# A change to a kernel

A Trainium2 kernel in raw Bass. Each change is traced through the code before it is run; then its result is given, and at the end why.

## The inputs

From the reference program:

~~~python
kernel_name = 'mk_prb_d4_jaxref_r8_d00b11'
~~~

The reference program's inputs, by name, type and shape:

~~~text
L0_attn_x: float32 [1, 1024, 256]
L0_attn_Wqd: float32 [256, 64]
L0_attn_Wqu: float32 [64, 256]
L0_attn_Wqr: float32 [64, 1024]
L0_attn_Wkvd: float32 [256, 64]
L0_attn_Wku: float32 [64, 256]
L0_attn_Wvu: float32 [64, 256]
L0_attn_Wkr: float32 [256, 64]
L0_attn_Wo: float32 [256, 256]
L0_ffn_W_gate: float32 [16, 256]
L0_ffn_W_qkv: float32 [768, 256]
L1_attn_Ws: float32 [256, 32]
L1_attn_Wa: float32 [256, 32]
L1_attn_Wo: float32 [256, 256]
L1_attn_bo: float32 [256]
L1_ffn_SU_ug: float32 [256]
L1_ffn_SU_dp: float32 [1024]
L1_ffn_Wscale_ug: float32 [2048]
L1_ffn_Wscale_dp: float32 [256]
L1_ffn_W_up: float32 [1024, 256]
L1_ffn_W_gate: float32 [1024, 256]
L1_ffn_W_down: float32 [256, 1024]
L2_attn_w_qkv: float32 [768, 256]
L2_attn_w_out: float32 [256, 256]
L2_ffn_gate_w: float32 [8, 256]
L2_ffn_w_gate: float32 [8, 128, 256]
L2_ffn_w_up: float32 [8, 128, 256]
L2_ffn_w_down: float32 [8, 256, 128]
L2_ffn_sh_gate: float32 [256, 256]
L2_ffn_sh_up: float32 [256, 256]
L2_ffn_sh_down: float32 [256, 256]
L2_ffn_se_gate_w: float32 [1, 256]
L3_attn_Wq: float32 [256, 256]
L3_attn_bq: float32 [256]
L3_attn_Wk: float32 [256, 256]
L3_attn_bk: float32 [256]
L3_attn_Wv: float32 [256, 256]
L3_attn_bv: float32 [256]
L3_attn_Wg: float32 [256, 256]
L3_attn_bg: float32 [256]
L3_ffn_w1: float32 [704, 256]
L3_ffn_w2: float32 [704, 256]
L3_ffn_w3: float32 [256, 704]
~~~

## The kernel

This version passes the check below. Parts that the changes do not touch are left out, as marked.

~~~python
from contextlib import ExitStack
import numpy as np
import concourse.bass as bass
from concourse import mybir
F32, F32R, BF16 = mybir.dt.float32, mybir.dt.float32r, mybir.dt.bfloat16
ALU = mybir.AluOpType
ACT = mybir.ActivationFunctionType
AX = mybir.AxisListType.X
P = 128
T, D = 1024, 256
NT, DC = T // P, D // P
HALF = 512
H, HD, RD, LAT = 16, 16, 64, 64
GH = 4
NG = H // GH
HV, VW = HD + 1, 32
RANK = 32
INTER, E, F3 = 1024, 8, 704
FC = INTER // P
# ... lines 20 to 24 left out
STACK = len(Q_PARTS) * HD
MLA = RD + HD
MLA_ONE = RD + 3 * HD
# ... lines 28 to 31 left out
        for part in range(1 + (j >= NT // 2)):
# ... lines 33 to 70 left out
READ, EXPONENTIAL = (368, 2.5), (400, 2)
MASKED, HANDOVER, SHORT = 1900, 480, 600
class Pace:
# ... lines 74 to 78 left out
    def unit(self, columns, width, reads=1):
# ... lines 80 to 88 left out
def points_of(groups, i, kt):
    heads = GH if kt < NT // 2 else GH // 2
# ... lines 91 to 152 left out
    through, n = {}, 0
    for name, count in names:
        n += count
        through[name] = n
    return through
def build(nc, ins, out):
    with ExitStack() as ctx:
# ... lines 160 to 164 left out
        def over(base, name, shape, at=0):
            return nc.alloc_sbuf_tensor_at(name, shape, F32R, offset=offset[base] + 4 * at)
        def sem(name):
            return ctx.enter_context(nc.semaphore(name))
# ... lines 169 to 177 left out
        Kg = sb("Kg", [P, T], BF16)
# ... lines 179 to 181 left out
        OT = sb("OT", [P, T])
        WA = sb("WA", [P, 7186])
        WB = sb("WB", [P, 4352])
        identf = sb("identf", [P, P])
# ... lines 186 to 206 left out
        head = sb("head", [P, GH])
# ... lines 208 to 230 left out
        psA = ctx.enter_context(nc.psum_tensor("psA", [P, 2, 2 * HALF], F32))
# ... lines 232 to 243 left out
        part = carve(WA)
# ... lines 245 to 250 left out
        part = carve(WA)
        w_qkv2, w_o2 = part(DC, 3 * D), part(DC, D)
# ... lines 253 to 257 left out
        part = carve(WB)
        w_up, w_dn, ws_dp = part(DC, INTER), part(FC, D), part(D)
        part = carve(Ks[:, 4 * T:])
        w_gt, h256, w_o1, w_sa = part(DC, INTER), part(DC, D), part(DC, D), part(DC, 2 * RANK)
        bo1 = part(D)
        part = carve(WB)
        w31, w32, w33 = part(DC, F3), part(DC, F3), part(F3C, D)
        part = carve(W3q)
# ... lines 266 to 269 left out
        lat = OT
# ... lines 271 to 277 left out
        def slot(t, n, rows=P, base=0):
            return t[base:base + rows, n * T:(n + 1) * T]
        def split_place(u):
            if u < 2:
                b = (Pr[:, 6 * T:6 * T + 3 * HALF], WA[:, w_qkv0_at:w_qkv0_at + 3 * HALF])[u]
                return (slot(Pr, 2), xnT[:, 1, :])[u], b.bitcast(BF16).rearrange("p (s t) -> p s t", s=3)
            if u == 6:
                flat = gate[:].rearrange("p c t -> p (c t)")
                return OT[:], flat[:, 0:3 * HALF].bitcast(BF16).rearrange("p (s t) -> p s t", s=3)
# ... lines 287 to 292 stand in the diff
            if p < 2:
                return slot(Pr, p), slot(Pr, 4 + p)
            return slot(WB, p % 2), slot(WB, 2) if p % 2 == 0 else slot(Qs, 7) if p == 3 else xnT[:, 0, :]
        key_stack = WA[:, 6784:6784 + NT * (STACK + 2) // 2].bitcast(BF16).rearrange("p (j s) -> p j s", j=NT)
        def masked_keys(h):
            return fT[:].rearrange("p c t -> p (c t)").bitcast(BF16)[:, h * T:(h + 1) * T]
        def tile_cols(j):
            return slice(j * P, (j + 1) * P)
        def gate_filled(m):
            return A["gate2 first"] - 1 + m if m < 2 else A["oT2"] + m - 1
# ... lines 303 to 306 left out
        def piece_sources(m):
            c = tile_cols(m % E)
# ... lines 309 to 315 left out
        d_q2 = dram("d_q2", (3, D, T), BF16)
        d_k2 = dram("d_k2", (3, D, T), BF16)
# ... lines 318 to 355 left out
        A = numbered(
# ... lines 357 to 419 left out
        consts_in, w0_in, w1_in, w2_in, w3_in, moe_in, w1b_in, w3m_in = (
            sem(n) for n in ("consts_in", "w0_in", "w1_in", "w2_in", "w3_in", "moe_in", "w1b_in", "w3m_in"))
        a_filled, a_drained, d_filled, d_drained = (
            sem(n) for n in ("a_filled", "a_drained", "d_filled", "d_drained"))
# ... lines 424 to 433 left out
        ident_in, w0b_in = sem("ident_in"), sem("w0b_in")
# ... lines 435 to 444 left out
        split_done, late_split_done = sem("split_done"), sem("late_split_done")
        split_stored = [sem(f"split_stored{n}") for n in range(3)]
        mla_in, rest_in = ([sem(f"{s}{n}") for n in range(2)] for s in ("mla_in", "rest_in"))
# ... lines 448 to 453 stand in the diff
        se_args, se_ready, comb_ready, comb_out = (
            sem(n) for n in ("se_args", "se_ready", "comb_ready", "comb_out"))
        comb_in = [sem(f"comb_in{e}") for e in range(E)]
# ... lines 457 to 464 left out
        N_CONSTS, N_W0, N_W0B, N_W1, N_W1B, N_W2, N_W3, N_W3M, N_MOE = 7, 7, 3, 4, 5, 7, 5, 4, 1
        block = ctx.enter_context(nc.Block())
        @block.sync
        def _(sp):
            def load(dst, src, s):
                sp.dma_start(dst, src).then_inc(s, 16)
# ... lines 471 to 490 left out
            def nope_store(u, part):
                load((d_qn, d_kn)[u // 2][part, tile_cols(u % 2), :], nope_place(u)[part], nope_stored)
            def rope_store(p, part):
                load(d_qr[part, tile_cols(p), :], rope_place(p)[1 - part], rope_stored)
# ... lines 495 to 499 left out
            halves = [slice(half * HALF, (half + 1) * HALF) for half in range(2)]
            nope_high = ((Qr, RD, HD, d_qn[0]), (Kr, RD, HD, d_kn[0]))
            nope_rest = ((Qr, RD + HD, HD, d_qn[0]), (Qr, RD + 2 * HD, HD, d_qn[1]),
                         (Kr, RD + HD, HD, d_kn[1]), (Kr, RD + 2 * HD, HD, d_kn[0]))
            def load_high(i, half):
                load_mla(i, halves[half], ((Qr, 0, RD, d_qr[0]), *nope_high), mla_in[half])
            def load_rest(i, half):
                load_mla(i, halves[half], (*nope_rest, (Qr2, 0, RD, d_qr[0]), (Qr2, RD, RD, d_qr[1])), rest_in[half])
            def load_stack(i):
# ... lines 509 to 518 stand in the diff
                    load(Ks[:].bitcast(BF16)[STACK:STACK + 1, o:o + GH * T], ins["c_ones4b"].bitcast(BF16), s)
            def place_nope(u, part, heads, row, s):
                t = (Qr, Kr)[u // 2]
                for h in heads:
                    load(slot(t, h, HD, row).bitcast(F32), nope_place(u)[part][h * HD:(h + 1) * HD, :], s)
            sp.wait_ge(v_cleared, 3)
            load(Kr[MLA_ONE:MLA_ONE + 1, 0:GH * T].bitcast(F32), onesf[0:GH * T // P, :], kr_in)
            sp.wait_ge(nope_cut, 1)
            place_nope(0, 0, (0, 1), RD, first_in[0])
            sp.wait_ge(nope_cut, 2)
            place_nope(2, 0, (0, 1), RD, first_in[0])
            sp.wait_ge(kr_ready, 1)
# ... lines 531 to 535 left out
            place_nope(0, 0, range(GH), RD + HD, first_rest_in)
            place_nope(2, 0, range(GH), RD + 2 * HD, first_rest_in)
            sp.wait_ge(nope_low, 1)
            place_nope(0, 1, range(GH), RD + 2 * HD, first_rest_in)
            sp.wait_ge(nope_low, 2)
            place_nope(2, 1, range(GH), RD + HD, first_rest_in)
            for p in range(2):
                sp.wait_ge(rope_low, p + 1)
                for k in range(2):
                    load(slot(Qr2, 2 * p + k, RD, RD).bitcast(F32), rope_place(p)[0][k * RD:(k + 1) * RD, :], first_rest_in)
            def store_rotated(p):
                sp.wait_ge(rope_high, p + 1)
                rope_store(p, 0)
                sp.wait_ge(rope_low, p + 1)
# ... lines 550 to 553 left out
            sp.wait_ge(split_done, 1)
            load(d_gq[:, tile_cols(0), :].rearrange("s d t -> d s t"), split_place(0)[1], split_stored[0])
            for u in (1, 3):
                sp.wait_ge(nope_low, 2 + u // 2 + 1)
                for part in range(2):
                    nope_store(u, part)
            sp.wait_ge(nope_stored, 16 * 8)
            sp.wait_ge(split_stored[0], 16)
            load_stack(1)
            for i in GROUPS[0]:
                if i == 1:
                    sp.wait_ge(split_done, 2)
                    load(d_gq[:, tile_cols(1), :].rearrange("s d t -> d s t"), split_place(1)[1], split_stored[1])
                if is_mla(i) and i < 2 * NG - 2:
                    store_rotated(i + 2)
                    store_rotated(i + 3)
                    sp.wait_ge(rope_stored, 16 * 2 * (i + 2))
                    if i == 0:
                        load_stack(3)
                    sp.wait_ge(a_filled, scored(i, NT // 2 - 1))
                    load_high(i + 2, 0)
                    sp.wait_ge(a_filled, A[f"att{i}"])
# ... lines 576 to 578 left out
                if i in (1, 3):
                    sp.wait_ge(a_filled, A[f"att{i}"])
                    sp.wait_ge(split_stored[1], 16)
# ... lines 582 to 587 left out
                if i == 2 * NG - 2:
                    sp.wait_ge(a_filled, A[f"att{i}"])
# ... lines 590 to 594 left out
            sp.wait_ge(d_drained, DU[f"o{2 * NG - 1}"])
            load(w_qkv2, tiles("Wqkv2T"), w2_in)
            load(w_o2, tiles("Wo2T"), w2_in)
            load(w_rt2, tiles("Wrt2T"), w2_in)
            load(w_eg, tiles("WegT"), w2_in)
            load(w_eu, tiles("WeuT"), w2_in)
            load(w_sg, tiles("WsgT"), w2_in)
            load(w_sd, tiles("WsdT"), w2_in)
            sp.wait_ge(d_drained, DU["mrowL1"])
            load(Q1[3 * RANK:3 * RANK + 1, :].bitcast(F32), mrow[0:NT, :], mrow_in)
            sp.wait_ge(d_drained, DU["down1"])
            load(w31, tiles("w31T"), w3_in)
            load(w32, tiles("w32T"), w3_in)
            full = F3 // P
# ... lines 609 to 621 stand in the diff
                    sp.wait_ge(split_stored[1], 16 * 2)
                    load_stack(GROUPS[2][0])
                if u == 2:
                    load_stack(GROUPS[2][1])
            sp.wait_ge(split_stored[0], 16 * 3)
            sp.wait_ge(split_stored[2], 16)
            sp.wait_ge(a_filled, A["v2"] + GH)
            load_stack(GROUPS[2][2])
            load_stack(GROUPS[2][3])
            sp.wait_ge(a_drained, A["cT"])
            load(d_cb, seT, comb_out)
            sp.wait_ge(comb_out, 16)
            sp.wait_ge(pv_done, NT * (LAST + 1) - 1)
            for e in range(E // 2):
                load(slot(Pr, e), d_cb[e:e + 1, :].broadcast_to([P, T]), comb_in[e])
            sp.wait_ge(pv_done, NT * (LAST + 1))
            for e in range(E // 2, E):
                load(slot(Pr, e), d_cb[e:e + 1, :].broadcast_to([P, T]), comb_in[e])
            sp.wait_ge(d_drained, DU[f"o{LAST}"])
# ... lines 641 to 643 left out
            sp.wait_ge(d_filled, DU["gsum"] + 2 * 4)
            load(w_ed, ins["WedT"].rearrange("(e p) n -> p e n", p=P), moe_in)
            for u in range(NT // 2):
                sp.wait_ge(d_drained, DU["down3"] - NT // 2 + u + 1)
                load(out.rearrange("(j p) d -> p j d", p=P)[:, 2 * u:2 * u + 2, :], x[:, 2 * u:2 * u + 2, :], stored)
            sp.wait_ge(stored, 16 * NT // 2)
        @block.gpsimd
        def _(pool):
            steps = [0]
            def link(instr):
                steps[0] += 1
                instr.then_inc(pool_step, 1)
                pool.wait_ge(pool_step, steps[0])
            def clear_values():
                link(pool.memset(Vh[:], 0.0))
                for j in range(NT):
# ... lines 660 to 670 stand in the diff
            pool.memset(onesf[:], 1.0).then_inc(v_cleared, 1)
            pool.wait_ge(w0_in, 16 * N_W0)
            h2 = RD // 2
# ... lines 674 to 680 left out
            pool.tensor_tensor(wq_low[:], WA[:, 2 * DC * P:2 * DC * P + 2 * T], wq_high[:],
                               ALU.subtract).then_inc(q_parts_ready, 1)
            pool.wait_ge(kr_ready, 1)
            pool.tensor_tensor(Kr2[0:RD, :], kr, slot(Kr, 0, RD).bitcast(F32), ALU.subtract).then_inc(kr_ready, 1)
            def rope_add(p):
                pool.wait_ge(d_drained, DU[f"rope{p}"])
                v, b = rope_place(p)
                pool.tensor_tensor(v, v, b, ALU.add).then_inc(rope_sum, 1)
            def rope_rest(p):
                pool.wait_ge(rope_high, p + 1)
                v, b = rope_place(p)
                pool.tensor_tensor(v.bitcast(F32R), v, b, ALU.subtract).then_inc(rope_low, 1)
            def nope_rest(u):
                pool.wait_ge(a_drained, A[f"nope{u}"])
                high_part, v = nope_place(u)
                pool.tensor_tensor(v.bitcast(F32R), v, high_part, ALU.subtract).then_inc(nope_low, 1)
# ... lines 697 to 701 left out
            def split_step(u, k, done=split_done):
                v, b = split_place(u)
                if k == 0:
                    link(pool.tensor_copy(b[:, 0], v))
                elif k == 1:
                    link(pool.tensor_tensor(v, v, b[:, 0], ALU.subtract))
                elif k == 2:
                    link(pool.tensor_copy(b[:, 1], v))
                else:
                    pool.tensor_tensor(b[:, 2], v, b[:, 1], ALU.subtract).then_inc(done, 1)
            def split(u, filled, done=split_done):
                pool.wait_ge(a_drained, filled)
                for k in range(4):
                    split_step(u, k, done)
# ... lines 716 to 718 left out
            def mask_exponentials(i, kt):
# ... lines 720 to 722 left out
                pool.affine_select(out=block_, in_=block_, pattern=[[0, GH], [1, P]], compare_op=ALU.is_ge, fill=0.0,
                                   base=0, channel_multiplier=-1).then_inc(masked, 1)
            STEPS_AT = (0, 4, 8, 12, 13, 14, 14, 14, 14)
            steps_1 = [(s, q, op) for s in range(3) for q in range(0, FC, 2 << s) for op in (ALU.add, ALU.subtract)]
            def butterfly(s, q, op):
# ... lines 728 to 730 left out
                done = pool.tensor_tensor(b[:, lo if op == ALU.add else hi], a[:, lo], a[:, hi], op)
# ... lines 732 to 752 left out
            def weights_low(cut, low, w, high_part):
                pool.wait_ge(cut, 1)
                for c in range(DC):
                    pool.tensor_tensor(low[:, c, :], w[:, c, :], high_part[:, c, :], ALU.subtract).then_inc(low1_ready, 1)
# ... lines 757 to 759 left out
            pool.tensor_tensor(Q1[RANK:2 * RANK, :], qk1[0:RANK, :], Q1[0:RANK, :], ALU.subtract).then_inc(q1_low, 1)
            pool.wait_ge(q1_low, 1)
            weights_low(gt_cut, gt_low, w_gt, gt_high)
            for c in range(DC):
                pool.wait_ge(xh_cut, c + 1)
                pool.tensor_tensor(xh_low[:, c, :], fT[:, c, :], xh_high[:, c, :], ALU.subtract).then_inc(xh_split, 1)
            pool.wait_ge(dn_cut, 2)
# ... lines 767 to 776 stand in the diff
                    op = pool.tensor_tensor(low, w, high_part, ALU.subtract)
                op.then_inc(piece_split, 1)
            for i in GROUPS[2]:
                for kt in range(NT):
# ... lines 781 to 791 left out
            pool.tensor_tensor(ed_low[:, 0:E // 2], w_ed[:, 0:E // 2], ed_high[0][:], ALU.subtract).then_inc(ed_split, 1)
            pool.wait_ge(w3m_cut, 1)
            pool.wait_ge(hid2_split, E)
            pool.tensor_tensor(w3m_low[:], w3m, w3m_high[:], ALU.subtract).then_inc(w3m_split, 1)
# ... lines 796 to 800 left out
        def _(act):
            n = [0]
            def take():
                n[0] += 1
                act.wait_ge(a_filled, n[0])
                return psA[:, (n[0] - 1) % 2, :]
            def copy_units(dsts):
                for dst in dsts:
                    src = take()
                    act.activation(dst, src[0:dst.shape[0], :] if len(dst.shape) == 2 else src, ACT.Copy).then_inc(a_drained, 1)
            def copy_half(dst, half):
                src = take().rearrange("p (c t) -> p c t", c=DC)
                act.activation(dst[:, :, half * HALF:(half + 1) * HALF], src, ACT.Copy).then_inc(a_drained, 1)
# ... lines 814 to 832 left out
            def attention(groups):
                for i in groups:
                    for kt in range(NT):
# ... lines 836 to 840 left out
                        if (i, kt) == (LAST, 1):
                            act.wait_ge(se_args, 1)
                            act.activation(sig3[:], lr[:, 9, 0:3 * NT].rearrange("p (j s) -> p j s", s=3), ACT.Exp,
                                           scale=-1.0).then_inc(se_ready, 1)
# ... lines 845 to 851 left out
                        if kt < NT // 2:
                            for h in range(GH):
                                src = take()
                                act.activation(place[:, h, q0:T], src[:, q0:T], ACT.Exp,
                                               scale=score_scale(i)).then_inc(a_drained, 1)
                        else:
                            for h in range(0, GH, 2):
                                src = take().rearrange("p (h t) -> p h t", h=2)
                                act.activation(place[:, h:h + 2, q0:T], src[:, :, q0 - HALF:HALF], ACT.Exp,
                                               scale=score_scale(i)).then_inc(a_drained, 1)
# ... lines 862 to 916 left out
            act.activation(lat_parts[0:LAT, :], src[0:LAT, :], ACT.Copy).then_inc(a_drained, 1)
            src = take()
            act.activation(nope_place(0)[0].bitcast(F32R), src, ACT.Copy).then_inc(nope_cut, 1)
            act.activation(nope_place(0)[1], src, ACT.Copy).then_inc(a_drained, 1)
            act.wait_ge(kr_sum, 1)
            act.activation(slot(Kr, 0, RD), kr, ACT.Copy)
            act.activation(slot(Kr, 1, RD), kr, ACT.Copy).then_inc(kr_ready, 1)
            src = take()
            act.activation(nope_place(2)[0].bitcast(F32R), src, ACT.Copy).then_inc(nope_cut, 1)
            rope_cut(0)
            act.activation(nope_place(2)[1], src, ACT.Copy).then_inc(a_drained, 1)
            rope_cut(1)
            for item in PRE0:
                if item == ("nope", 1) or item == ("nope", 3):
                    nope(item[1])
                elif item[0] == "qr2":
                    act.wait_ge(rope_placed, 2)
                    act.activation(Qr2[0:RD, :], Qr[0:RD, 0:GH * T].bitcast(F32), ACT.Copy).then_inc(qr2_ready, 1)
                elif item[0] == "gq":
                    copy_units([split_place(item[1])[0]])
                elif item[0] == "router":
                    act.activation(rt[:, 0, :], take()[:, 0:NT * H], ACT.Copy).then_inc(a_drained, 1)
# ... lines 939 to 946 left out
            act.activation(up_high[:], w_up, ACT.Copy).then_inc(up_cut, 1)
            def first_values(u):
                src = take().rearrange("p (j d) -> p j d", d=D)
                act.activation(V1[:, 4 * u:4 * u + 4, 0:D], src, ACT.Copy).then_inc(a_drained, 1)
            act.wait_ge(pv_done, NT * 2 * NG)
            act.activation(OT[:, HALF:T], psO[:, HALF:T], ACT.Copy).then_inc(o_drained, 1)
# ... lines 953 to 959 left out
            act.activation(Q1[0:RANK, :], q, ACT.Copy).then_inc(q1_ready, 1)
            act.wait_ge(k1_ready, 1)
            act.activation(Q1[2 * RANK:3 * RANK, :], q, ACT.Copy).then_inc(a_drained, 1)
            first_values(1)
            act.wait_ge(w1b_in, 16 * N_W1B)
            act.activation(gt_high[:], w_gt, ACT.Copy).then_inc(gt_cut, 1)
            act.activation(gam[:, 0:1], ln[:, 1, 0:1], ACT.Exp)
            def cut_transformed(c):
                act.wait_ge(a_drained, A["xh"] - DC + c + 1)
                act.activation(xh_high[:, c, :], fT[:, c, :], ACT.Copy).then_inc(xh_cut, 1)
            copy_units([fT[:, c, :] for c in range(DC)])
            for kt in range(NT):
                src = take()
                act.activation(slot(Pr, kt)[:, kt * P:T], src[:, kt * P:T], ACT.Exp,
                               scale=float(1.0 / np.sqrt(RANK))).then_inc(a_drained, 1)
            for c in range(DC):
                cut_transformed(c)
            def cut_hidden(m):
                act.wait_ge(d_drained, DU["pv1"] + 2 * (m + 1))
                act.activation(hid1_high[:, m, :], slot(Qs, m), ACT.Copy).then_inc(hid1_cut, 1)
            for m in range(FC):
# ... lines 981 to 983 left out
                act.activation(gate[:, m % 2, :], src, ACT.Silu,
                               scale=su[:, DC + 2 * FC + m:DC + 2 * FC + m + 1]).then_inc(a_drained, 1)
                if m >= 2:
                    cut_hidden(m - 2)
                else:
                    act.wait_ge(d_filled, DU["pv1"])
                    half = slice(m * FC // 2, (m + 1) * FC // 2)
# ... lines 991 to 1007 stand in the diff
            maxima_row(GROUPS[2][0])
            attention(GROUPS[2])
            for m in range(E + DC):
# ... lines 1011 to 1019 left out
                if DC <= m <= E:
                    act.activation(hid2_high[:, m - DC, :], slot(Qs, m - DC), ACT.Copy).then_inc(hid2_cut, 1)
                if m == E:
                    act.wait_ge(d_drained, DU["gsum"] + 2 * E)
                    act.activation(hid2_high[:, E - 1, :], slot(Qs, E - 1), ACT.Copy).then_inc(hid2_cut, 1)
                if m == E - 1:
                    act.wait_ge(moe_in, 16 * N_MOE)
                    for half in range(2):
                        act.activation(ed_high[half][:], w_ed[:, half * E // 2:(half + 1) * E // 2],
                                       ACT.Copy).then_inc(ed_cut, 1)
            act.wait_ge(w3m_in, 16 * N_W3M)
            act.wait_ge(d_filled, DU["up2"])
            act.activation(w3m_high[:], w3m, ACT.Copy).then_inc(w3m_cut, 1)
            for half, pieces in ((0, (0, 1, 2)), (1, (3,))):
                std(chosen=pieces)
                src = take().rearrange("p (c t) -> p c t", c=DC)
                act.activation(xn_high[:, :, half * HALF:(half + 1) * HALF], src, ACT.Copy).then_inc(high3_ready, 1)
# ... lines 1037 to 1043 left out
            def cut(m):
                act.wait_ge(d_drained, DU["q3"] + 2 * (m + 1))
                r = f3_rows(m)
                act.activation(slot(hid_high, HIGH_PLACES[m], r), slot(Ks, m, r), ACT.Copy).then_inc(hid_cut, 1)
# ... lines 1048 to 1058 left out
        def _(dve):
# ... lines 1060 to 1065 left out
            def link(instr):
                steps[0] += 1
                instr.then_inc(dve_step, 1)
                dve.wait_ge(dve_step, steps[0])
# ... lines 1070 to 1079 left out
            def norm(tiles=(0, NT)):
# ... lines 1081 to 1084 left out
                dve.tensor_scalar(ln[:, 0, s], mv[:, s, 1], EPS_LN, None, ALU.add).then_inc(ln_var, 1)
# ... lines 1086 to 1092 left out
                for j in js:
                    dve.tensor_scalar(xn[:, j, :], x[:, j, :], mv[:, j, 0:1], ln[:, 4, j:j + 1],
                                      ALU.subtract, ALU.mult).then_inc(xn_ready, 1)
            norms = [0]
            def rope(p):
# ... lines 1098 to 1101 left out
                elif p == 5:
                    dve.wait_ge(a_drained, A["gq1"])
                for dst, table in zip(rope_place(p), (cos, sin)):
                    for half in range(2):
                        c = slice(half * HALF, (half + 1) * HALF)
                        dve.tensor_tensor(dst[:, c], take(), table[:, c], ALU.mult).then_inc(d_drained, 1)
                if p == 0:
                    dve.wait_ge(d_drained, n[0])
                    v, b = rope_place(p)
                    dve.tensor_tensor(v, v, b, ALU.add).then_inc(first_sum, 1)
            def first_of(dst, eq, best, width, rank):
# ... lines 1113 to 1125 stand in the diff
                    dve.tensor_reduce(mx[:, j, part, h0:h0 + nh], src, AX, ALU.max).then_inc(d_drained, 1)
            def negated_maxima(heads):
                dve.wait_ge(d_drained, n[0])
                dve.tensor_reduce(mneg[:, 0:heads, :], mx[:, :, :, 0:heads].rearrange("p j s h -> p h j s"),
                                  AX, ALU.max, negate=True).then_inc(max_ready, 1)
# ... lines 1131 to 1133 left out
            def maxima_rows(dst, rows):
# ... lines 1135 to 1137 left out
                dst = dst[0:rows, :]
                dve.tensor_copy(dst.bitcast(F32R) if dst.dtype == F32 else dst,
                                src[0:rows, 0:P]).then_inc(d_drained, 1)
            def outputs(i, halves=(0, 1)):
                for b in halves:
# ... lines 1143 to 1145 left out
                    cols = slice(g * GH * HD, (g + 1) * GH * HD)
# ... lines 1147 to 1246 left out
            def query_latent():
                dve.wait_ge(a_drained, A["lat"])
                dve.tensor_tensor(lat_parts[LAT:P, :], lat[0:LAT, :], lat_parts[0:LAT, :],
                                  ALU.subtract).then_inc(q_parts_ready, 1)
            def key_rope():
# ... lines 1252 to 1257 left out
                dve.tensor_tensor(kr, kr, kr_t, ALU.add).then_inc(kr_sum, 1)
            def router():
                logits, shifted = (rt[:, k, :].rearrange("p (j h) -> p j h", h=H) for k in range(2))
                small = rt[:, 3, :].rearrange("p (k j) -> p k j", j=NT)
                dve.wait_ge(a_drained, A["router"])
                link(dve.tensor_reduce(small[:, 0], logits, AX, ALU.max))
                top = small[:, 0].unsqueeze(2).broadcast_to([P, NT, H])
                dve.tensor_tensor(shifted, logits, top, ALU.subtract).then_inc(rt_shift, 1)
# ... lines 1266 to 1277 left out
            def selected(j):
                by_dim = lambda v: v.rearrange("p (s d h) -> p s d h", s=2, h=H)
                by_head = lambda v: v.rearrange("p (s h d) -> p s h d", s=2, h=H)
# ... lines 1281 to 1312 left out
            at(f"o{2 * NG - 1}")
            link(dve.memset(K1[3 * RANK:3 * RANK + 1, :].bitcast(F32), 1.0))
            dve.memset(V1[:, :, D:D + 1], 1.0).then_inc(ones1_ready, 1)
            dve.wait_ge(a_filled, A["qk1"])
            k = psA[RANK:2 * RANK, (A["qk1"] - 1) % 2, :]
# ... lines 1318 to 1321 left out
            dve.tensor_tensor(K1[2 * RANK:3 * RANK, :], qk1[RANK:2 * RANK, :], K1[RANK:2 * RANK, :],
                              ALU.subtract).then_inc(parts1_ready, 1)
            for j, part, w in MAX1:
                dve.tensor_reduce(mx[:, j, part, 0:1], take()[:, 0:w], AX, ALU.max).then_inc(d_drained, 1)
# ... lines 1326 to 1331 stand in the diff
                link(dve.reciprocal(rec[:, 0, 0:1], src[:, D:D + 1]))
                dve.scalar_tensor_tensor(x[:, j, :], src[:, 0:D], rec[:, 0, 0:1], x[:, j, :],
                                         ALU.mult, ALU.add).then_inc(d_drained, 1)
                dve.wait_ge(d_drained, n[0])
                link(dve.tensor_tensor(x[:, j, :], x[:, j, :], bo1, ALU.add))
            at("pv1")
            def hidden_low(m):
                dve.wait_ge(hid1_cut, m + 1)
                dve.tensor_tensor(hid1_low[:, m, :], slot(Qs, m), hid1_high[:, m, :], ALU.subtract).then_inc(hid1_split, 1)
            for m in range(FC):
                dve.wait_ge(a_drained, A["s1"] + m + 1)
# ... lines 1343 to 1362 left out
            def experts_chosen():
                dve.wait_ge(d_drained, DU["rt2"])
                link(dve.tensor_reduce(m1, sc, AX, ALU.max))
                link(dve.tensor_tensor(eq, sc, spread(m1), ALU.is_equal))
                first_of(ind1, eq, best, E, rank)
                link(dve.tensor_scalar(t1, ind1, -1.0, 1.0, ALU.mult, ALU.add))
                link(dve.tensor_tensor(rest, sc, t1, ALU.mult))
                link(dve.tensor_scalar(t1, ind1, LOWEST, None, ALU.mult))
                link(dve.tensor_tensor(rest, rest, t1, ALU.add))
                link(dve.tensor_reduce(m2, rest, AX, ALU.max))
                link(dve.tensor_tensor(eq, rest, spread(m2), ALU.is_equal))
                first_of(ind2, eq, best, E, rank)
                link(dve.tensor_tensor(args[:, :, 0], m1, m2, ALU.subtract))
                link(dve.tensor_tensor(args[:, :, 1], m2, m1, ALU.subtract))
                dve.tensor_copy(args[:, :, 2], r9[0][:, :, E]).then_inc(se_args, 1)
            def experts_weighted():
                dve.wait_ge(se_ready, 1)
                link(dve.tensor_scalar(sig3[:], sig3[:], 1.0, None, ALU.add))
                link(dve.reciprocal(sig3[:], sig3[:]))
# ... lines 1382 to 1392 stand in the diff
            dve.tensor_copy(gam[:, 4:8], src[:, 0:4]).then_inc(d_drained, 1)
            at("gsum")
            dve.wait_ge(d_drained, n[0])
            link(dve.tensor_tensor(gam[:, 6:7], gam[:, 6:7], gam[:, 7:8], ALU.add))
            link(dve.tensor_scalar(gam[:, 4:7], gam[:, 4:7], 1.0 / (D * F3), EPS_Q, ALU.mult, ALU.add))
            link(dve.tensor_scalar(gam[:, 8:11], gam[:, 4:7], 0.5, None, ALU.mult))
            link(dve.tensor_scalar(gam[:, 4:7], gam[:, 4:7], -0.5, None, ALU.mult))
            pieces = [(k, *(t[0:(f3_rows(c) if k == 2 else P), c, :] for t in (w, q)))
                      for k, (w, q) in enumerate(((w31, q31), (w32, q32), (w33, q33))) for c in range(w.shape[1])]
            def quantise(k, v, dst):
# ... lines 1403 to 1405 left out
                link(dve.scalar_tensor_tensor(dst, v, gam[0:r, 8 + k:9 + k], tmp, ALU.is_gt, ALU.subtract))
            for m in range(E + DC):
# ... lines 1408 to 1411 left out
                def hidden2_low(e):
                    dve.wait_ge(hid2_cut, e + 1)
                    dve.tensor_tensor(hid2_low[:, e, :], slot(Qs, e), hid2_high[:, e, :],
                                      ALU.subtract).then_inc(hid2_split, 1)
# ... lines 1416 to 1421 left out
                if m == E:
                    dve.wait_ge(ed_cut, 2)
                    dve.tensor_tensor(ed_low[:, E // 2:E], w_ed[:, E // 2:E], ed_high[1][:], ALU.subtract).then_inc(ed_split2, 1)
# ... lines 1425 to 1436 left out
            def transformed_low(half):
                dve.wait_ge(high3_ready, half + 1)
                cols = slice(half * HALF, (half + 1) * HALF)
                src = psA[:, (A["xnT3"] - DC + half) % 2, :].rearrange("p (c t) -> p c t", c=DC)
                dve.tensor_tensor(xn_low[:, :, cols], src, xn_high[:, :, cols], ALU.subtract).then_inc(a_drained, 1)
# ... lines 1442 to 1450 left out
            for c in range(DC):
                dve.wait_ge(a_drained, A["xnT3"] + c + 1)
# ... lines 1453 to 1455 left out
                dve.tensor_tensor_scan(slot(Qs, 6 + c), onesf[:, 0:1].broadcast_to([P, T]), slot(Qs, 4 + c), 0.0,
                                       ALU.mult, ALU.add).then_inc(cum_ready, 1)
            at("v3")
            for c in range(DC):
                dve.wait_ge(a_drained, A["k3"] + c + 1)
# ... lines 1461 to 1481 left out
        def _(pe):
            na, nd = [0], [0]
            def a_unit():
                na[0] += 1
                if na[0] > 2:
                    pe.wait_ge(a_drained, na[0] - 2)
                return psA[:, (na[0] - 1) % 2, :]
# ... lines 1489 to 1501 left out
            def features(weights, rhs, chunks=None, halves=(0, 1), dst=None):
                dst = a_unit() if dst is None else dst
                for half in halves:
                    c = slice(half * HALF, (half + 1) * HALF)
                    terms = [(weights(k), rhs(k, c)) for k in (chunks or range(DC))]
                    op = product(dst[0:terms[0][0].shape[1], c], terms)
                if 1 in halves:
                    op.then_inc(a_filled, 1)
# ... lines 1510 to 1514 left out
            def normed(k, c):
                return xnT[:, k, c]
            def cols(w, a, b):
                return lambda k: w[:, k, a:b]
# ... lines 1519 to 1553 left out
            def maxima_unit(i, j, h0, nh, w, part):
# ... lines 1555 to 1557 left out
                rows = MLA if is_mla(i) else STACK
# ... lines 1559 to 1571 left out
            def maxima_transpose(i, heads):
                pe.wait_ge(max_ready, maxima_of(i))
                dst = d_unit()
                pe.transpose(dst[0:heads * NT, 0:P], mneg[:, 0:heads, :].rearrange("p h j -> p (h j)"),
                             identf[:]).then_inc(d_filled, 1)
# ... lines 1577 to 1586 left out
            def score_units(i, kt):
                rows = MLA_ONE + 1 if is_mla(i) else STACK + 1
                def one(heads):
                    dst = a_unit()
                    for b, h in enumerate(heads):
                        second = (Kr2[:, tile_cols(kt)], lambda lo, hi: Qr2[:, h * T + lo:h * T + hi]) if is_mla(i) else None
# ... lines 1593 to 1599 left out
                    op.then_inc(a_filled, 1)
# ... lines 1601 to 1619 left out
            def output_transposes(i, halves=(0, 1)):
# ... lines 1621 to 1624 left out
                for b in halves:
                    dst = d_unit()
                    for j in range(4):
                        op = pe.transpose(dst[:, tile_cols(j)], OT[:, tile_cols(4 * b + j)], identf[:])
                    op.then_inc(d_filled, 1)
            def arrived(i):
# ... lines 1631 to 1637 left out
                elif is_shared(i):
                    pe.wait_ge(shared_in[(i // 2) % 2], 16 * SHARED_DMAS * (i // 4 + 1))
                    pe.wait_ge(a_drained, A["gk"])
                else:
# ... lines 1642 to 1657 stand in the diff
                    for j in KV_FIRST:
                        selected_unit(j)
                behind = None
                for i in groups:
# ... lines 1662 to 1672 left out
                    for kt in range(NT):
                        if i == 2 * NG - 1 and kt == OUT0_KT:
                            pe.wait_ge(d_drained, DU[f"o{2 * NG - 2}"])
# ... lines 1676 to 1681 left out
                        heads, one = score_units(i, kt)
# ... lines 1683 to 1719 left out
                        if i == 2 * NG - 1 and kt in DOWN0_AT:
                            pe.wait_ge(a_drained, A["oT0"])
# ... lines 1722 to 1727 left out
            def value_tile(j):
                if j % 4 == 0:
                    value_place[0] = a_unit()
                op = product(value_place[0][:, (j % 4) * D:(j % 4 + 1) * D],
                             [(xnT[:, k, tile_cols(j)], w_qkv2[:, k, 2 * D:3 * D]) for k in range(DC)])
                if j % 4 == 3:
                    op.then_inc(a_filled, 1)
# ... lines 1735 to 1829 left out
            pe.wait_ge(a_drained, A["xnT1"])
            values1(0, values_place)
            second, qk_place = a_unit(), a_unit()
            features(cols(w_sa, 0, 2 * RANK), normed, halves=(0,), dst=qk_place)
            transposed_half(xn, NT, 1, second)
            pe.wait_ge(a_drained, A["xnT1b"])
            features(cols(w_sa, 0, 2 * RANK), normed, halves=(1,), dst=qk_place)
            values1(1, a_unit())
            pe.wait_ge(a_drained, A["qk1"])
# ... lines 1839 to 1855 left out
            for kt in range(NT):
# ... lines 1857 to 1861 left out
                op.then_inc(a_filled, 1)
            at("s1", "mrowL1")
            pe.wait_ge(a_drained, A["s1"])
            for j in range(NT):
                dst = d_unit()
                product(dst[:, 0:D + 1], [(slot(Pr, kt)[:, tile_cols(j)], V1[:, kt, :]) for kt in range(j + 1)]).then_inc(d_filled, 1)
# ... lines 1868 to 1871 left out
            for m in range(FC):
                features(thrice(gt_high, gt_low, m), hadamard, range(3 * DC))
# ... lines 1874 to 1876 left out
            for u in range(NT // 2):
                dst = d_unit()
                for k in range(2):
                    t = tile_cols(2 * u + k)
# ... lines 1881 to 1884 left out
                                     [(hid1_high[:, m, t], dn_high[:, m, :]), (hid1_high[:, m, t], dn_low[:, m, :]),
                                      (hid1_low[:, m, t], dn_high[:, m, :])], start=m == 0, stop=m == FC - 1)
                op.then_inc(d_filled, 1)
            at("gate1", "down1")
# ... lines 1889 to 1896 stand in the diff
            def weights2(m, g):
                low = egu_low[:, g] if m < E else (sg_low, su_low)[g][:]
                return lambda k: low[:, k // 3, tile_cols(m % E)] if k % 3 == 1 else piece(m)[:, g, k // 3, :]
            for m in range(E + DC):
# ... lines 1901 to 1904 left out
                features(weights2(m, 0), parts2, range(3 * DC))
# ... lines 1906 to 1914 left out
            pe.wait_ge(a_drained, A["oT2"])
# ... lines 1916 to 1935 left out
            second = a_unit()
            key, (v00, v01, v10, v11) = a_unit(), [d_unit() for _ in range(4)]
            pe.wait_ge(high3_ready, 1)
            pe.wait_ge(a_drained, A["xnT3"] - 1)
# ... lines 1940 to 1943 left out
            for chunks in ((0, 1, 3, 4), (2, 5)):
                if 2 in chunks:
                    pe.wait_ge(a_drained, A["xnT3"])
# ... lines 1947 to 1949 left out
                if 2 in chunks:
                    k_op.then_inc(a_filled, 1)
# ... lines 1952 to 2037 left out
~~~

## The check

Each version is built for the chip and then run in the instruction-level simulator with its race detector on. The run must end, and the outputs must be finite and agree with the reference within bounds. A version can fail by a data race, a semaphore race, a deadlock, NaN or inf, wrong values, a read of memory that it has not written, or a refusal by the build. The simulator fills memory that was never written with NaN and refuses most reads of bytes that still belong to an earlier tile. The race detector takes semaphore waits and drains, with what follows from them, as order. Queue order serves between TensorE's matmuls and transposes, except in the row-tile case below; on another engine it does not order a compute instruction's write after an earlier compute instruction's read, whatever the distance. It also counts as data races, when nothing orders them, two engines on one PSUM bank and 32-partition quadrant, reads included; two matmuls from different row tiles of one tiling mode into one bank and quadrant; and two Pool instructions in which different Q7 cores both read or both write the same 16 partitions, the cores being counted from each operand's start partition. A wait on an engine's compute instruction covers its earlier compute instructions. Most reads of SBUF or PSUM bytes last written under another tensor's name are refused, padding included.

## Change 1, to the kernel above

~~~diff
--- before.py
+++ after.py
@@ -287,6 +287,7 @@
             b = 2560 * (u % 3)
             return (Pr[:, b:b + T],
                     Pr[:, b + T:b + 2560].bitcast(BF16).rearrange("p (s t) -> p s t", s=3))
+        w_q2, w_k2 = (t.rearrange("p (c n) -> p c n", c=DC) for t in (Kg[:].bitcast(F32), OT[:, 0:DC * D]))
         def nope_place(u):
             return slot(Qs, 4 + 2 * (u // 2)), slot(Qs, 5 + 2 * (u // 2))
         def rope_place(p):
@@ -448,6 +449,7 @@
         shared_in = [sem(f"shared_in{n}") for n in range(2)]
         stack_in = [sem(f"stack_in{n}") for n in range(4)]
         part0_cut, keys_masked, head_ready = sem("part0_cut"), sem("keys_masked"), sem("head_ready")
+        by_dimension = sem("by_dimension")
         max_ready, mrow_in = sem("max_ready"), sem("mrow_in")
         pv_done, masked = sem("pv_done"), sem("masked")
         butterflies, had_ready, ones1_ready = sem("butterflies"), sem("had_ready"), sem("ones1_ready")
@@ -509,10 +511,12 @@
                 g = head_group(i)
                 s = shared_in[(i // 2) % 2] if is_shared(i) else stack_in[i % 4]
                 o, rows = stack_place(i), slice(g * GH * HD, (g + 1) * GH * HD)
+                heads = slice(g % 2 * GH, (g % 2 + 1) * GH)
                 def parts(t, d, order):
                     for r, part in enumerate(order):
-                        load(t[:].bitcast(BF16)[r * HD:(r + 1) * HD, o:o + GH * T].rearrange("p (h t) -> p h t", h=GH),
-                             d[part, rows, :].rearrange("(h d) t -> d h t", d=HD), s)
+                        src = (d[part, rows, :].rearrange("(h d) t -> d h t", d=HD) if i < 2 * NG else
+                               d[part, tile_cols(g // 2), :].rearrange("(d h) t -> d h t", d=HD)[:, heads, :])
+                        load(t[:].bitcast(BF16)[r * HD:(r + 1) * HD, o:o + GH * T].rearrange("p (h t) -> p h t", h=GH), src, s)
                 parts(Qs, d_gq if i < 2 * NG else d_q2, Q_PARTS)
                 if i >= 2 * NG:
                     parts(Ks, d_k2, K_PARTS)
@@ -609,13 +613,9 @@
             load(w33[:, 0:full, :], ins["w33T"][0:full * P, :].rearrange("(c p) n -> p c n", p=P), w3_in)
             load(w33[0:F3 - full * P, full, :], ins["w33T"][full * P:F3, :], w3_in)
             load(su[:, 0:4 * DC], ins["b3"], w3_in)
-            for u in range(4):
-                n = 3 + u
-                if u == 0:
-                    sp.wait_ge(split_done, n)
-                else:
-                    sp.wait_ge(late_split_done, u)
-                load((d_q2, d_k2)[u % 2][:, tile_cols(u // 2), :].rearrange("s d t -> d s t"),
+            for u, n in enumerate((4, 3, 5, 6)):
+                sp.wait_ge(late_split_done, u + 1)
+                load((d_q2, d_k2)[(n + 1) % 2][:, tile_cols(u // 2), :].rearrange("s d t -> d s t"),
                      split_place(n)[1], split_stored[n % 3])
                 if u == 1:
                     sp.wait_ge(split_stored[0], 16 * 2)
@@ -660,11 +660,6 @@
                     op = pool.memset(Vh_heads(j)[:, :, HD:HV], 1.0)
                 op.then_inc(v_cleared, 1)
             pool.memset(otmp[:], 0.0).then_inc(spare_ready, 1)
-            link(pool.memset(head[:], 1.0))
-            link(pool.affine_select(out=head[:], in_=head[:], pattern=[[-HD, GH]], compare_op=ALU.is_ge, fill=0.0,
-                                    base=0, channel_multiplier=1))
-            pool.affine_select(out=head[:], in_=head[:], pattern=[[HD, GH]], compare_op=ALU.is_ge, fill=0.0,
-                               base=HD - 1, channel_multiplier=-1).then_inc(head_ready, 1)
             link(pool.memset(Vg[:], 0.0))
             clear_values()
             pool.memset(Vg[:, :, HD:HD + 1], 1.0).then_inc(v_cleared, 1)
@@ -767,10 +762,10 @@
             pool.tensor_tensor(dn_low[:], w_dn, dn_high[:], ALU.subtract).then_inc(dn_split, 1)
             pool.wait_ge(d_filled, DU["up1"])
             clear_values()
-            for u in (1, 2, 3):
+            for u, n in enumerate((4, 3, 5, 6)):
                 pool.wait_ge(a_drained, A["xnT2"] + u + 1)
-                for k in (1, 2, 3):
-                    split_step(3 + u, k, late_split_done)
+                for k in range(0 if n == 4 else 1, 4):
+                    split_step(n, k, late_split_done)
             def piece_low(m):
                 pool.wait_ge(piece_cut, m + 1)
                 for w, low, high_part in piece_sources(m):
@@ -991,17 +986,30 @@
                     act.activation(dn_high[:, half], w_dn[:, half], ACT.Copy).then_inc(dn_cut, 1)
             cut_hidden(FC - 2)
             cut_hidden(FC - 1)
+            act.wait_ge(w2_in, 16 * N_W2)
+            for w, a in ((w_q2, 0), (w_k2, D)):
+                for c in range(DC):
+                    by_head = w_qkv2[:, c, a:a + D].rearrange("p (u h d) -> p u d h", u=2, d=HD)
+                    op = act.activation(w[:, c, :].rearrange("p (u d h) -> p u d h", u=2, d=HD), by_head, ACT.Copy)
+            op.then_inc(by_dimension, 1)
             std()
             copy_units([xnT[:, c, :] for c in range(DC)])
-            for u in range(4):
-                v, b = split_place(3 + u)
+            for unit in (4, 3, 5, 6):
+                v, b = split_place(unit)
                 src = take()
-                act.activation(b[:, 0], src, ACT.Copy).then_inc(part0_cut, 1)
+                if unit == 4:
+                    act.wait_ge(head_ready, 1)
+                    for h in range(GH):
+                        act.activation(masked_keys(h)[:, 0:HALF], src[:, 0:HALF], ACT.Copy,
+                                       scale=head[:, h:h + 1]).then_inc(keys_masked, 1)
+                    act.wait_ge(keys_masked, 2 * GH)
+                else:
+                    act.activation(b[:, 0], src, ACT.Copy).then_inc(part0_cut, 1)
                 act.activation(v, src, ACT.Copy).then_inc(a_drained, 1)
             act.wait_ge(v_cleared, 4)
             value_units()
             act.activation(gam[:, 0:1], ln[:, 1, 0:1], ACT.Exp)
-            act.wait_ge(late_split_done, 3)
+            act.wait_ge(late_split_done, 4)
             act.wait_ge(split_stored[0], 16 * 2)
             act.wait_ge(split_stored[1], 16 * 2)
             act.wait_ge(split_stored[2], 16)
@@ -1113,13 +1121,6 @@
                 link(dve.tensor_tensor(eq, eq, rank, ALU.mult))
                 link(dve.tensor_reduce(best, eq, AX, ALU.max))
                 link(dve.tensor_tensor(dst, eq, best.unsqueeze(2).broadcast_to([P, NT, width]), ALU.is_equal))
-            def split(u, filled, rows=P):
-                dve.wait_ge(a_drained, filled)
-                v, b = split_place(u)
-                v, b = v[0:rows], b[0:rows]
-                link(dve.tensor_tensor(v, v, b[:, 0], ALU.subtract))
-                link(dve.tensor_copy(b[:, 1], v))
-                dve.tensor_tensor(b[:, 2], v, b[:, 1], ALU.subtract).then_inc(split_done, 1)
             def row_maxima(units):
                 for j, part, h0, nh, w in units:
                     src = take()[:, 0:nh * w].rearrange("p (h k) -> p h k", h=nh)
@@ -1326,6 +1327,9 @@
             negated_maxima(1)
             maxima_rows(mrow, NT)
             at("mrowL1")
+            dve.wait_ge(ident_in, 16)
+            dve.tensor_reduce(head[:], identf[:].rearrange("p (d h) -> p h d", d=HD)[:, 0:GH, :], AX, ALU.add).then_inc(head_ready, 1)
+            dve.wait_ge(head_ready, 1)
             dve.wait_ge(w1b_in, 16 * N_W1B)
             for j in range(NT):
                 src = take()
@@ -1382,11 +1386,9 @@
                 link(dve.tensor_tensor(ind1, ind1, spread(sig3[:, :, 0]), ALU.mult))
                 link(dve.tensor_tensor(ind2, ind2, spread(sig3[:, :, 1]), ALU.mult))
                 dve.tensor_tensor(comb, ind1, ind2, ALU.add).then_inc(comb_ready, 1)
-            split(3, A["xnT2"] + 1)
-            dve.wait_ge(part0_cut, 2)
-            dve.wait_ge(head_ready, 1)
+            dve.wait_ge(a_filled, A["xnT2"] + 1)
             for h in range(GH):
-                dve.tensor_scalar(masked_keys(h), split_place(4)[1][:, 0], head[:, h:h + 1], None,
+                dve.tensor_scalar(masked_keys(h)[:, HALF:T], psA[:, A["xnT2"] % 2, HALF:T], head[:, h:h + 1], None,
                                   ALU.mult).then_inc(keys_masked, 1)
             attention(GROUPS[2])
             src = take()
@@ -1642,16 +1644,16 @@
                     pe.wait_ge(stack_in[i % 4], 16 * STACK_DMAS)
             def attention(groups):
                 if groups[0] > 0:
-                    pe.wait_ge(keys_masked, GH)
-                    last_keys = None
+                    pe.wait_ge(keys_masked, 2 * GH)
+                    pe.wait_ge(part0_cut, 1)
                     for k, (j, part, h0, nh, w) in enumerate(MAX_UNITS):
                         maxima_unit(groups[0], j, h0, nh, w, part)
-                        if k == 3:
-                            last_keys = a_unit()
-                        if k in (3, 8):
-                            features(cols(w_qkv2, 3 * P, 4 * P), normed, halves=(k // 8,), dst=last_keys)
-                        if k >= 13 and k % 3 == 1 and k < 13 + 3 * NT:
-                            value_tile((k - 13) // 3)
+                        if k in (3, 10):
+                            second = a_unit()
+                        if k in (3, 7, 10, 14):
+                            features(cols((w_q2, w_k2)[k // 10], P, 2 * P), normed, halves=(int(k in (7, 14)),), dst=second)
+                        if k >= 18 and k % 2 == 0 and k < 18 + 2 * NT:
+                            value_tile((k - 18) // 2)
                     maxima_transpose(groups[0], GH)
                     arrived(groups[0])
                 if groups[0] == 0:
@@ -1889,8 +1891,9 @@
             transposed(xn, ready=2 * NT)
             pe.wait_ge(a_drained, A["xnT2"])
             pe.wait_ge(w2_in, 16 * N_W2)
-            for m in (0, 2, 1):
-                features(cols(w_qkv2, m * P, (m + 1) * P), normed)
+            pe.wait_ge(by_dimension, 1)
+            for w in (w_k2, w_q2):
+                features(cols(w, 0, P), normed)
             attention(GROUPS[2])
             pe.wait_ge(x2_split, DC)
             parts2 = lambda k, c: (x2_high, x2_high, x2_low)[k % 3][:, k // 3, c]
~~~

### Trace

**Step 1. The hunks in order.**
- Views: `w_q2` over `Kg` (bf16 seen as F32) and `w_k2` over `OT[:, 0:512]`.
- A new semaphore, `by_dimension`.
- `load_stack`: for i >= 2*NG the DRAM rows are read as (d h) in a 128-row tile.
- SP stores: order 4, 3, 5, 6, each waiting on `late_split_done`.
- Pool: `head` setup removed; the split loop takes all four units, with k=0 added for unit 4.
- ACT: eight-head reorder of Q and K weights, then units 4, 3, 5, 6; half of `masked_keys` from PSUM.
- DVE: `split` removed; `head` from a reduce of `identf`; the other half of `masked_keys` from PSUM.
- PE: new waits, new weights, new interleave in the maxima loop, `by_dimension` wait.

**Step 2. Shapes of the reordered weights.** `Kg` is [128, 1024] bf16, 2048 bytes, hence 512 F32 = DC*D. `OT[:, 0:512]` is the same size. The source view "p (u h d) -> p u d h" with u=2, d=16 gives [128, 2, 16, 8] at steps 128, 1, 16. The destination "(u d h)" has the same shape. Three free dims and SBUF to SBUF are legal on ScalarE, and the copy keeps fp32. Column u*128 + d*8 + h then holds head 8u+h, dim d. Both Q (a=0) and K (a=256) get the same permutation, so dot products over 128 rows are unaffected.

**Step 3. DRAM layout against the loads.** Unit 4 goes to (n+1)%2 = 1, `d_k2`, rows of tile 0 (u//2 = 0). Unit 3 goes to `d_q2`, tile 0. Unit 5 goes to `d_q2`, tile 1; unit 6 to `d_k2`, tile 1. PE makes unit 4 from `w_k2` 0:P, unit 3 from `w_q2` 0:P, and at k=3,7 `(w_q2, w_k2)[0]` P:2P, at k=10,14 `[1]` P:2P. These match. For g=3 the load takes tile 1, "(d h) t -> d h t" with h=8, heads 4:8, thus heads 12..15. For g=0 it takes heads 0..3 of tile 0. Each source is [16, 4, 1024], equal to the destination view.

**Step 4. Store semaphores.** Does a wait name the wrong slot? `split_stored[n % 3]`: unit 4 takes [1] from 16 to 32, unit 3 takes [0] from 16 to 32, unit 5 gives [2] 16, unit 6 gives [0] 48. At u == 1 the printed wait on [1] for 32 follows both stores; the line for [0] is `sp.wait_ge(split_stored[0], 16 * 2)`. The final waits are 48 and 16. The sums hold.

**Step 5. The head mask.** `identf` viewed as "p (d h) -> p h d" with d=16 gives h=8; 0:GH keeps [128, 4, 16]. The sum over d at (p, h) is 1 exactly when p % 8 == h, the row rule of step 2. Row p=9 is d=1, h=1; old ranges of 16 rows would now be wrong, and they are gone. The reduce is fp32. `dve.wait_ge(head_ready, 1)` orders the DVE's own later scalar read, which matters since a same-engine scalar read can be stale; ACT has `act.wait_ge(head_ready, 1)`. The Pool removal takes out only `head` writes and two links; `link` counts its own steps, so no number shifts.

**Step 6. PSUM banks at unit 4.** Can ACT and DVE collide? The unit is number A["xnT2"]+1, so its index is A["xnT2"] % 2, as DVE writes. One unit is 1024 F32, 4 KiB, two banks. ACT reads 0:HALF, DVE reads HALF:T, different banks. The Trainium skill's PSUM page says that reads against reads on one bank and quadrant collide too, so the full-width `activation(v, src)` is the sensitive one. It comes after `act.wait_ge(keys_masked, 2 * GH)`; four increments from each engine make 8, and only all of them reach 8. The next PE writer of those banks, unit A+3, waits for a_drained A+1, posted after that copy.

**Step 7. The write to `fT`.** `masked_keys(h)` covers 1024 bf16 of 4096; ACT and DVE write disjoint halves. Earlier accesses of `fT` include the ACT cuts and the Pool `xh_low`. `xh_cut` leads Pool to `xh_split`; the PE line that waits on it is left out. The old DVE write rested on the same unit-fill chain. ACT's own read before its write is covered too: its cuts feed work that PE completed before a later `take()`. DVE sees PE after `by_dimension` and a_filled A+1, which cover ACT's cuts.

**Step 8. Pool splits.** For n=4, u=0: wait a_drained A+1, then k=0 copies v to b[:,0], linked, then 1, 2, 3. For n=3, u=1: wait A+2; ACT wrote b[:,0] before v, so the wait covers it. n=6: A+4. `late_split_done` reaches 4, SP waits 1..4, ACT waits 4 before the exponentials reuse `Pr`. Removing DVE's `split(3)` removes the third `split_done` increment that the old SP wait for 3 used, and that wait is gone. Any DVE call of `split` in left-out lines cannot be checked.

**Step 9. Lifetime of the new places.** `w_k2` lies in `OT`, and unit 6 writes `OT[:]` as its v. ACT's `take()` for unit 6 needs the a_filled at k=14, after the last `w_k2` matmul, so this is closed. `w_q2` is last read at k=7; nothing printed writes `Kg` afterwards. Before the reorder, `Kg` served the layer 0 shared groups and `OT` their output transposes; ACT has since taken many later PE units, which covers those reads. Tensors laid over these bytes by `over(...)` are in lines left out.

**Step 10. The ACT read of `w_qkv2`.** `act.wait_ge(w2_in, 16 * N_W2)` needs seven loads, all issued after DU o15 and before SP's mrowL1 wait, so no cycle forms. PE waits `by_dimension` 1; the last of four copies per weight pair carries the increment, and it covers the earlier ones.

**Step 11. PE order and deadlock.** PE fills units 4 and 3, then waits keys_masked 8 and part0_cut 1. ACT needs only a_filled A+1 and head_ready; DVE needs a_filled A+1 before its maxima takes. ACT then cuts unit 3 and gives part0_cut 1, which PE wants for the Q high part. At k=3 unit A+3 waits a_drained A+1; at k=10 unit A+4 waits A+2. Both are reached without PE. Value tiles run k=18, 20, ..., 32, j=0..7; the passing loop needed k up to 34, so MAX_UNITS is long enough. Filling order in the maxima loop is Q, K, then values, as ACT takes them.

**Step 12. Weighing.** No fault follows from the printed lines. The riskiest access is ACT's full read of the unit 4 PSUM pair beside DVE's reads of its second bank, closed by `act.wait_ge(keys_masked, 2 * GH)`. The remaining doubt is an unseen tensor over `Kg` or `OT` that `down1` might still read. The forecast is a pass.

Verdict before the run: it passes the check (chance of passing: 80 in 100).

### Result

The version passed the check. It also gave the right result on a Trainium2 chip.

## Why change 1 passed

A near version failed with a data race:

~~~text
PsumBankConflict: PSUM bank conflict (core 0): Activation READ(psA) and the earlier DVE READ(psA) both use PSUM bank 0, partitions 0-31, and nothing orders them: the earlier instruction is DVE instruction #641 and engine Activation is only synchronized with DVE instructions through #639.
[cut]
~~~

From that version to this one:

~~~diff
--- before.py
+++ after.py
@@ -1000,7 +1000,8 @@
                 if unit == 4:
                     act.wait_ge(head_ready, 1)
-                    for h in range(GH // 2):
-                        act.activation(masked_keys(h), src, ACT.Copy, scale=head[:, h:h + 1]).then_inc(keys_masked, 1)
-                    act.wait_ge(keys_masked, GH)
+                    for h in range(GH):
+                        act.activation(masked_keys(h)[:, 0:HALF], src[:, 0:HALF], ACT.Copy,
+                                       scale=head[:, h:h + 1]).then_inc(keys_masked, 1)
+                    act.wait_ge(keys_masked, 2 * GH)
                 else:
                     act.activation(b[:, 0], src, ACT.Copy).then_inc(part0_cut, 1)
@@ -1387,6 +1388,6 @@
                 dve.tensor_tensor(comb, ind1, ind2, ALU.add).then_inc(comb_ready, 1)
             dve.wait_ge(a_filled, A["xnT2"] + 1)
-            for h in range(GH // 2, GH):
-                dve.tensor_scalar(masked_keys(h), psA[:, A["xnT2"] % 2, :], head[:, h:h + 1], None,
+            for h in range(GH):
+                dve.tensor_scalar(masked_keys(h)[:, HALF:T], psA[:, A["xnT2"] % 2, HALF:T], head[:, h:h + 1], None,
                                   ALU.mult).then_inc(keys_masked, 1)
             attention(GROUPS[2])
@@ -1644,5 +1645,5 @@
             def attention(groups):
                 if groups[0] > 0:
-                    pe.wait_ge(keys_masked, GH)
+                    pe.wait_ge(keys_masked, 2 * GH)
                     pe.wait_ge(part0_cut, 1)
                     for k, (j, part, h0, nh, w) in enumerate(MAX_UNITS):
~~~

The easiest place to break is unit 4, where ScalarE and VectorE both read one `psA` unit, since the PSUM page has reads on one bank and quadrant collide too. A unit is 1024 F32 per partition, 4 KiB, so two banks of 2 KiB. ScalarE now reads `src[:, 0:HALF]` and VectorE reads `psA[:, A["xnT2"] % 2, HALF:T]`: 512 F32 each, one bank each, so their overlap in time is harmless. ScalarE's later full-width `act.activation(v, src, ACT.Copy)` does touch VectorE's bank. It comes after `act.wait_ge(keys_masked, 2 * GH)`; each engine gives four increments, so 8 is reached only when all VectorE reads are done.

The near version divided the work by heads: `range(GH // 2)` on ScalarE and `range(GH // 2, GH)` on VectorE, each over the full width. Both engines then read both banks with no wait between them. The message names an Activation read and a DVE read of `psA`, bank 0, with ScalarE synchronized only through DVE #639 and the conflict at #641. The pair is likely a ScalarE head copy and a VectorE `tensor_scalar`. The near version's `act.wait_ge(keys_masked, GH)` stood after the head copies, so it protected only the full copy.

The trace in hindsight. The forecast was right. Step 6 decided it: it put the two halves in different banks, applied the read-against-read rule, and closed the full-width read with the count of 8. One detail is false: step 10 names DU o15, but `2 * NG - 1` with NG = 4 is 7, so SP waits for `DU["o7"]` before the seven loads; its conclusion is not affected. Recounted: the stores reach 32 on `split_stored[1]`, 48 on `split_stored[0]` and 16 on `split_stored[2]`; the value tiles run at k = 18 to 32, eight of them, where the old loop ended at 34. Step 7 rested partly on left-out lines for the order between the Pool's `fT` reads and the new writes, and step 9 for what else lies over `Kg` and `OT`. Step 8 left open other calls of the removed `split`. The pass settles these three for this version in the simulator, and the chip run gave the right result.

To carry over. When a change lets ScalarE and VectorE share the reading of one PSUM unit and nothing orders their reads, check that it is divided by bank or by 32-partition quadrant and not by head over the full width, and that any later full-width read waits for all of the other engine's reads.
